# Row dispatch for the mixture-of-experts layers: a semaphore per top-k choice and a wait on the previous scatter of that choice

A Trainium2 kernel in raw Bass, reviewed for correctness before it was run.

## The reference

~~~python
import numpy as np
import jax
import jax.numpy as jnp
def _softmax(x, axis=-1):
    return jax.nn.softmax(x, axis=axis)
def _gelu(x):
    return jax.nn.gelu(x, approximate=True)
def _silu(x):
    return jax.nn.silu(x)
def _sigmoid(x):
    return jax.nn.sigmoid(x)
def _layernorm(x, axis=-1, eps=1e-05):
    m = jnp.mean(x, axis=axis, keepdims=True)
    v = jnp.var(x, axis=axis, keepdims=True)
    return (x - m) / jnp.sqrt(v + eps)
def _scatter_add(tgt, idx, src, axis=0):
    return tgt.at[idx].add(src)
def _segment_sum(src, seg, n):
    return jax.ops.segment_sum(src, seg, n)
kernel_name = 'mk_macaron_d1_jaxref_r8_90f061'
def setup_inputs(seed: int=0):
    np.random.seed(seed)
    _w = jnp.asarray
    def _L0_attn_setup():
        import jax, jax.numpy as jnp
        import numpy as np
        D_MODEL = 128
        EXPAND = 2
        HEADDIM = 64
        D_STATE = 128
        D_CONV = 4
        D_INNER = EXPAND * D_MODEL
        NHEADS = D_INNER // HEADDIM
        CONV_DIM = D_INNER + 2 * D_STATE
        EPS = 1e-05
        def _causal_depthwise_conv(u, w, b):
            B, L, C = u.shape
            up = jnp.pad(u, ((0, 0), (D_CONV - 1, 0), (0, 0)))
            y = b
            for k in range(D_CONV):
                y = y + up[:, k:k + L, :] * w[:, k]
            return y
        def _rms(v):
            return v * jax.lax.rsqrt(jnp.mean(v * v, axis=-1, keepdims=True) + EPS)
        key = jax.random.key(seed)
        ks = jax.random.split(key, 8)
        d_in_proj = 2 * D_INNER + 2 * D_STATE + NHEADS
        x = jax.random.normal(ks[0], (2, 256, D_MODEL), jnp.float32)
        W_in = jax.random.normal(ks[1], (D_MODEL, d_in_proj), jnp.float32) * D_MODEL ** (-0.5)
        conv_w = jax.random.normal(ks[2], (CONV_DIM, D_CONV), jnp.float32) * 0.2
        conv_b = jnp.zeros((CONV_DIM,), jnp.float32)
        dt = jnp.exp(jax.random.uniform(ks[3], (NHEADS,), jnp.float32, minval=np.log(0.001), maxval=np.log(0.1)))
        dt_bias = dt + jnp.log(-jnp.expm1(-dt))
        A_log = jnp.log(jax.random.uniform(ks[4], (NHEADS,), jnp.float32, minval=1.0, maxval=16.0))
        D = jnp.ones((NHEADS,), jnp.float32)
        norm_w = jnp.ones((D_INNER,), jnp.float32)
        W_out = jax.random.normal(ks[5], (D_INNER, D_MODEL), jnp.float32) * D_INNER ** (-0.5)
        return dict(x=x, W_in=W_in, conv_w=conv_w, conv_b=conv_b, dt_bias=dt_bias, A_log=A_log, D=D, norm_w=norm_w, W_out=W_out)
    _L0_attn_in = _L0_attn_setup()
    def _L0_ffn_setup():
        import jax, jax.numpy as jnp
        import numpy as np
        TOP_K = 2
        key = jax.random.key(seed)
        k0, k1, k2, k3, k4 = jax.random.split(key, 5)
        B, S, D, H, E = (4, 256, 128, 256, 8)
        x = jax.random.normal(k0, (B, S, D), dtype=jnp.float32)
        router_w = jax.random.normal(k1, (E, D), dtype=jnp.float32) * D ** (-0.5)
        w_gate = jax.random.normal(k2, (E, D, H), dtype=jnp.float32) * D ** (-0.5)
        w_up = jax.random.normal(k3, (E, D, H), dtype=jnp.float32) * D ** (-0.5)
        w_down = jax.random.normal(k4, (E, H, D), dtype=jnp.float32) * H ** (-0.5)
        return {'x': x, 'router_w': router_w, 'w_gate': w_gate, 'w_up': w_up, 'w_down': w_down}
    _L0_ffn_in = _L0_ffn_setup()
    _d = {'L0_attn_x': _L0_attn_in['x'], 'L0_attn_W_in': _L0_attn_in['W_in'], 'L0_attn_conv_w': _L0_attn_in['conv_w'], 'L0_attn_conv_b': _L0_attn_in['conv_b'], 'L0_attn_dt_bias': _L0_attn_in['dt_bias'], 'L0_attn_A_log': _L0_attn_in['A_log'], 'L0_attn_D': _L0_attn_in['D'], 'L0_attn_norm_w': _L0_attn_in['norm_w'], 'L0_attn_W_out': _L0_attn_in['W_out'], 'L0_ffn_router_w': _L0_ffn_in['router_w'], 'L0_ffn_w_gate': _L0_ffn_in['w_gate'], 'L0_ffn_w_up': _L0_ffn_in['w_up'], 'L0_ffn_w_down': _L0_ffn_in['w_down']}
    _x0 = _d['L0_attn_x']
    _d['L0_attn_x'] = jax.random.normal(jax.random.fold_in(jax.random.key(seed), 1), (8, 1024, 128), dtype=_x0.dtype)
    del _x0
    return _d
def reference(L0_attn_x, L0_attn_W_in, L0_attn_conv_w, L0_attn_conv_b, L0_attn_dt_bias, L0_attn_A_log, L0_attn_D, L0_attn_norm_w, L0_attn_W_out, L0_ffn_router_w, L0_ffn_w_gate, L0_ffn_w_up, L0_ffn_w_down):
    def _L0_attn_ref(x, W_in, conv_w, conv_b, dt_bias, A_log, D, norm_w, W_out):
        import jax, jax.numpy as jnp
        import numpy as np
        D_MODEL = 128
        EXPAND = 2
        HEADDIM = 64
        D_STATE = 128
        D_CONV = 4
        D_INNER = EXPAND * D_MODEL
        NHEADS = D_INNER // HEADDIM
        CONV_DIM = D_INNER + 2 * D_STATE
        EPS = 1e-05
        def _causal_depthwise_conv(u, w, b):
            B, L, C = u.shape
            up = jnp.pad(u, ((0, 0), (D_CONV - 1, 0), (0, 0)))
            y = b
            for k in range(D_CONV):
                y = y + up[:, k:k + L, :] * w[:, k]
            return y
        def _rms(v):
            return v * jax.lax.rsqrt(jnp.mean(v * v, axis=-1, keepdims=True) + EPS)
        b, l, _ = x.shape
        zxbcdt = x @ W_in
        z = zxbcdt[..., :D_INNER]
        xBC = zxbcdt[..., D_INNER:D_INNER + CONV_DIM]
        dt = jax.nn.softplus(zxbcdt[..., -NHEADS:] + dt_bias)
        xBC = jax.nn.silu(_causal_depthwise_conv(xBC, conv_w, conv_b))
        xs = xBC[..., :D_INNER].reshape(b, l, NHEADS, HEADDIM)
        Bm = xBC[..., D_INNER:D_INNER + D_STATE]
        Cm = xBC[..., D_INNER + D_STATE:]
        A = -jnp.exp(A_log)
        decay = jnp.exp(dt * A)
        def step(h, inp):
            dec_t, dt_t, x_t, B_t, C_t = inp
            h = h * dec_t[:, :, None, None] + (dt_t[:, :, None] * x_t)[..., None] * B_t[:, None, None, :]
            y_t = jnp.einsum('bhpn,bn->bhp', h, C_t)
            return (h, y_t)
        h0 = jnp.zeros((b, NHEADS, HEADDIM, D_STATE), x.dtype)
        xs_t = (decay.transpose(1, 0, 2), dt.transpose(1, 0, 2), xs.transpose(1, 0, 2, 3), Bm.transpose(1, 0, 2), Cm.transpose(1, 0, 2))
        _, ys = jax.lax.scan(step, h0, xs_t)
        y = ys.transpose(1, 0, 2, 3) + D[None, None, :, None] * xs
        y = y.reshape(b, l, D_INNER)
        y = _rms(y * jax.nn.silu(z)) * norm_w
        out = y @ W_out
        return _rms(out) + x
    def _L0_ffn_ref(x, router_w, w_gate, w_up, w_down):
        import jax, jax.numpy as jnp
        import numpy as np
        TOP_K = 2
        B, S, D = x.shape
        E = router_w.shape[0]
        xt = x.reshape(-1, D)
        logits = xt @ router_w.T
        topk_vals, topk_idx = jax.lax.top_k(logits, TOP_K)
        g = jax.nn.sigmoid(topk_vals)
        g = g / (g.sum(axis=-1, keepdims=True) + 1e-10)
        out = jnp.zeros_like(xt)
        for e in range(E):
            ge = jnp.sum(jnp.where(topk_idx == e, g, jnp.zeros_like(g)), axis=-1)
            h = jax.nn.silu(xt @ w_gate[e]) * (xt @ w_up[e])
            out = out + ge[:, None] * (h @ w_down[e])
        return out.reshape(B, S, D)
    x = L0_attn_x
    x = x + 0.5 * _L0_ffn_ref(_layernorm(x, axis=-1), L0_ffn_router_w, L0_ffn_w_gate, L0_ffn_w_up, L0_ffn_w_down)
    x = x + _L0_attn_ref(_layernorm(x, axis=-1), L0_attn_W_in, L0_attn_conv_w, L0_attn_conv_b, L0_attn_dt_bias, L0_attn_A_log, L0_attn_D, L0_attn_norm_w, L0_attn_W_out)
    x = x + 0.5 * _L0_ffn_ref(_layernorm(x, axis=-1), L0_ffn_router_w, L0_ffn_w_gate, L0_ffn_w_up, L0_ffn_w_down)
    return x
_drawn_inputs = setup_inputs
def setup_inputs(seed=0):
    import zlib
    import numpy as np
    out = dict(_drawn_inputs(seed))
    spreads = {'L0_attn_conv_b': (0.0, 0.1), 'L0_attn_D': (1.0, 0.2), 'L0_attn_norm_w': (1.0, 0.2)}
    factors = {'L0_attn_A_log': 52.552}
    for name, (base, spread) in spreads.items():
        noise = np.random.default_rng([zlib.crc32(name.encode()), seed]).standard_normal(out[name].shape)
        drawn = base * np.exp(spread * noise) if base else spread * noise
        out[name] = jnp.asarray(drawn.astype(out[name].dtype))
    for name, factor in factors.items():
        out[name] = (out[name] * factor).astype(out[name].dtype)
    return out
~~~

## The kernel before

This version passed the check below.

Parts that the change does not touch are left out, as marked.

~~~python
import concourse.bass as bass
from concourse import mybir
from contextlib import ExitStack
P = 128
D = 128
BATCH, SEQ = 8, 1024
N = BATCH * SEQ
TILES = N // P
E = 8
H = 256
XB = 4
T = 512
HALF = TILES // 2
SLOTS = N // T + E - 1
REGION = N // 2 + T
WROW = 2 * H + 2 * D
LN_EPS = 1e-5
INNER = 2 * D
HEADS, HD = 4, 64
STATE = 128
CONV = INNER + 2 * STATE
CH = CONV // P
CONV_K = 4
ZW = INNER + HEADS
CT = SEQ // P
FLOOR = -110.0
# ... lines 27 to 30 left out
ALU = mybir.AluOpType
ACT = mybir.ActivationFunctionType
AX = mybir.AxisListType
# ... lines 34 to 43 left out
def build(nc, io, out):
    ctx = ExitStack()
    with ctx:
        def sb(name, shape, dt=fp32):
            return ctx.enter_context(nc.sbuf_tensor(name, shape, dt))
        def sem(name):
            return ctx.enter_context(nc.semaphore(name))
        banks = [ctx.enter_context(nc.psum_tensor(f"bank{i}", [P, 512], fp32)) for i in range(8)]
# ... lines 52 to 74 left out
        w_dram = nc.dram_tensor("w_split", (E * P, 2 * WROW), fp32, kind="Internal").ap()
        xd_dram = [nc.dram_tensor(f"x_dispatched{h}", (E * REGION, D), fp32, kind="Internal").ap() for h in range(2)]
        yd_dram = [nc.dram_tensor(f"y_dispatched{h}", (SLOTS * T, D), fp32, kind="Internal").ap() for h in range(2)]
# ... lines 78 to 108 left out
        class MixerWeights:
            STEPS = CONV_K + 2
# ... lines 111 to 149 left out
        class Setup:
# ... lines 151 to 181 left out
            def dve(self, dve, e):
# ... lines 183 to 186 left out
                nc.vector.tensor_copy(w[:, 0:WROW], self.w_raw[:, e % 2, :]).then_inc(self.s_high, 1)
                dve.wait_ge(self.s_high, e + 1)
                nc.vector.tensor_tensor(w[:, WROW:], self.w_raw[:, e % 2, :], w[:, 0:WROW].bitcast(fp32),
                                        ALU.subtract).then_inc(self.s_split, 1)
            def pool(self, pool):
                c = Chain(pool, sem("constants_chain"))
                nc.gpsimd.memset(ones[:], 1.0)
                nc.gpsimd.memset(ones_bf[:], 1.0)
                nc.gpsimd.memset(ident[:], 0.0)
                nc.gpsimd.memset(earlier8[:], 1.0)
                nc.gpsimd.memset(zeros[:], 0.0)
                c(nc.gpsimd.memset(region_step[:], float(REGION)))
                up = dict(pattern=[[1, P]], base=0, channel_multiplier=-1, fill=0.0)
                down = dict(pattern=[[-1, P]], base=0, channel_multiplier=1)
                nc.gpsimd.affine_select(out=ident[:], in_=ident[:], compare_op=ALU.not_equal, fill=1.0, **down)
                nc.gpsimd.affine_select(out=before_bf[:], in_=ones_bf[:], compare_op=ALU.is_gt, **up)
                nc.gpsimd.affine_select(out=upto[:], in_=ones[:], compare_op=ALU.is_ge, **up)
                nc.gpsimd.affine_select(out=after[:], in_=ones[:], compare_op=ALU.is_gt, fill=0.0, **down)
                nc.gpsimd.affine_select(out=earlier8[:], in_=earlier8[:], compare_op=ALU.is_gt,
                                        pattern=[[1, E], [-1, E]], base=0, channel_multiplier=0, fill=0.0)
                nc.gpsimd.memset(region_step[:, 0:1], 0.0)
                for to, pattern, base in ((rank8, [[-1, E]], E), (thresh, [[T, N // 2 // T]], 0), (slot_no, [[1, SLOTS]], 0),
                                          (region, [[REGION, E]], 0)):
                    last = nc.gpsimd.iota(to[:], pattern=pattern, base=base, channel_multiplier=0,
                                          allow_small_or_imprecise_dtypes=True)
                c(last)
                pool.sem_inc(self.s_const, 1)
        gate = sb("gate", [P, 2, TILES])
        slots_used = sb("slots_used", [P, 2], i32)
        slot_at = sb("slot_at", [P, 2, 2, SLOTS], i32)
        row = [sb("row1", [P, TILES], i32), sb("row2", [P, TILES], i32)]
        row_y = [sb("row_y1", [P, TILES], i32), sb("row_y2", [P, TILES], i32)]
        def rsqrt(c, r, v, tmp):
            c(nc.vector.tensor_scalar(r.bitcast(i32), v.bitcast(i32), -0.5, float(0x5F3759DF), ALU.mult, ALU.add))
            for _ in range(3):
                c(nc.vector.tensor_tensor(tmp, r, r, ALU.mult))
                c(nc.vector.scalar_tensor_tensor(out=tmp, in0=tmp, scalar=-0.5, in1=v, op0=ALU.mult, op1=ALU.mult))
                c(nc.vector.scalar_tensor_tensor(out=r, in0=tmp, scalar=1.5, in1=r, op0=ALU.add, op1=ALU.mult))
        def scatter(t, sent):
            for k in range(2):
                nc.gpsimd.indirect_dma_start(out=xd_dram[t // HALF], in_=xn_sb[:, t, :], in_offset=None,
                                             out_offset=bass.IndirectOffsetOnAxis(ap=row[k][:, t:t + 1], axis=0)
                                             ).then_inc(sent, 16)
        def gather(t, to, back):
            for k in range(2):
                nc.gpsimd.indirect_dma_start(out=to[k][:], out_offset=None, in_=yd_dram[t // HALF],
                                             in_offset=bass.IndirectOffsetOnAxis(ap=row_y[k][:, t:t + 1], axis=0)
                                             ).then_inc(back, 16)
        class Combine:
            s_back = [sem(f"rows_back{i}") for i in range(4)]
            s_one = sem("first_added")
            s_both = sem("both_added")
            def __init__(self, tb, layer):
                self.shift = TILES * layer
                self.y_in = [[tb(f"y_in{i}{k}", [P, D]) for k in range(2)] for i in range(4)]
            def wait_done(self, eng, tiles):
                eng.wait_ge(self.s_both, tiles + self.shift)
            def pool(self, pool, t):
                n = t + self.shift
                if n >= 4:
                    pool.wait_ge(self.s_both, n - 3)
                gather(t, self.y_in[n % 4], self.s_back[n % 4])
            def dve(self, dve, t):
                n = t + self.shift
                dve.wait_ge(self.s_back[n % 4], 32 * (n // 4 + 1))
                y = self.y_in[n % 4]
                nc.vector.scalar_tensor_tensor(out=x_sb[:, t, :], in0=y[0][:], scalar=gate[:, 0, t:t + 1],
                                               in1=x_sb[:, t, :], op0=ALU.mult, op1=ALU.add).then_inc(self.s_one, 1)
                dve.wait_ge(self.s_one, n + 1)
                nc.vector.scalar_tensor_tensor(out=x_sb[:, t, :], in0=y[1][:], scalar=gate[:, 1, t:t + 1],
                                               in1=x_sb[:, t, :], op0=ALU.mult, op1=ALU.add).then_inc(self.s_both, 1)
        G = 16
        XG = G // 4
        Q = TILES // G
        QH = Q // 2
        ROUTED = Q - 1
        def router(tag, tb):
            stats = tb("stats", [P, 2, G, 6])
            mv = tb("mv", [P, 2, G, 2])
            var = tb("var", [P, G])
            rstd = tb("rstd", [P, 2, G])
# ... lines 268 to 270 left out
            sel = tb("sel", [P, 2, TILES, E])
            best = tb("best", [P, 2, TILES])
            gsum = tb("gsum", [P, TILES])
            work = tb("work", [P, G, E])
            work2 = tb("work2", [P, G])
            selb = [tb(f"selb{i}", [P, G, E], bf16) for i in range(2)]
            carry = [tb(f"carry{i}", [P, E], bf16) for i in range(2)]
            tsum = tb("tsum", [P, E])
            at = tb("at", [P, G, E])
            cmp8t = tb("cmp8t", [P, E, N // 2 // T])
            need = tb("need", [P, E])
            total = tb("total", [P, 1])
            count = tb("count", [P, E])
            cmp8 = tb("cmp8", [P, E, E])
            first = tb("first", [P, E])
            offset = tb("offset", [P, E])
            step = tb("step", [P, E])
            cmpslot = tb("cmpslot", [P, SLOTS, E])
            slotf = tb("slotf", [P, 2, SLOTS])
            pad_at = tb("pad_at", [P, 2, E], i32)
            big = tb("big", [P, HALF, E])
            big2 = tb("big2", [P, HALF])
            s_ms = sem(f"{tag}_moments")
            s_xn = sem(f"{tag}_normed")
            s_tr = sem(f"{tag}_transposed")
            s_xT = sem(f"{tag}_xT_in_sbuf")
            s_lg = sem(f"{tag}_logits_made")
            s_ch = sem(f"{tag}_chain")
            s_gt = sem(f"{tag}_sigmoid")
            s_lread = sem(f"{tag}_logits_read")
            s_cread = sem(f"{tag}_counts_read")
            s_selb = sem(f"{tag}_selected")
            s_cnt = sem(f"{tag}_counted")
            s_row = sem(f"{tag}_rows_known")
            s_total = sem(f"{tag}_totals")
            s_tread = sem(f"{tag}_totals_read")
            s_pad = sem(f"{tag}_pads_known")
            s_pw = sem(f"{tag}_pads_written")
            s_sent = sem(f"{tag}_rows_sent")
            class Router:
                signals = dict(chain=s_ch, logits_read=s_lread, counts_read=s_cread, turned_read=s_xT, rows=s_row,
                               chosen=s_selb, sigmoid=s_gt, pads=s_pad, pads_written=s_pw, sent=s_sent, total_read=s_tread)
                chained = 0
                xT = None
                @staticmethod
                def stats(dve, c, q, tiles):
                    if q >= 2:
                        dve.wait_ge(s_xn, XG * (q - 1))
                    for j in tiles:
                        last = nc.vector.bn_stats(stats[:, q % 2, j, :], x_sb[:, G * q + j, :])
                    c(last)
                @staticmethod
                def moments(dve, c, q):
                    i = q % 2
                    for j in range(G):
                        last = nc.vector.bn_aggr(mv[:, i, j, :], stats[:, i, j, :])
                    c(last)
                    c(nc.vector.tensor_scalar(var[:], mv[:, i, :, 1], LN_EPS, None, ALU.add))
                    rsqrt(c, rstd[:, i, :], var[:], ntmp[:])
                    nc.vector.scalar_tensor_tensor(out=shift[:, i, :], in0=mv[:, i, :, 0], scalar=-1.0,
                                                   in1=rstd[:, i, :], op0=ALU.mult, op1=ALU.mult).then_inc(s_ms, 1)
                @staticmethod
                def choose(dve, c, q, bank):
                    i = q % 2
                    tiles = slice(G * q, G * q + G)
                    full = [P, G, E]
                    dve.wait_ge(s_lg, q + 1)
                    nc.vector.tensor_copy(logit[:], bank[:, 0:G * E].rearrange("p (j e) -> p j e", e=E)).then_inc(s_lread, 1)
                    dve.wait_ge(s_lread, q + 1)
                    for k in range(2):
                        c(nc.vector.tensor_reduce(best[:, k, tiles], logit[:], AX.X, ALU.max))
                        c(nc.vector.tensor_tensor(work[:], logit[:], bc(best[:, k, tiles].unsqueeze(2), full), ALU.is_equal))
                        c(nc.vector.tensor_tensor(work[:], work[:], bc(rank8[:].unsqueeze(1), full), ALU.mult))
                        c(nc.vector.tensor_reduce(work2[:], work[:], AX.X, ALU.max))
                        c(nc.vector.tensor_tensor(sel[:, k, tiles, :], work[:], bc(work2[:].unsqueeze(2), full), ALU.is_equal))
                        if k == 0:
                            c(nc.vector.scalar_tensor_tensor(out=logit[:], in0=sel[:, 0, tiles, :], scalar=-3e38,
# ... lines 348 to 371 left out
                def slots(dve, c, h, bank):
# ... lines 373 to 399 left out
                    c(nc.vector.tensor_copy(slot_at[:, h, :, :], slotf[:]))
                    full = [P, HALF, E]
                    tiles = slice(HALF * h, HALF * h + HALF)
                    for k in range(2):
                        c(nc.vector.tensor_tensor(big[:], sel[:, k, tiles, :], bc(offset[:].unsqueeze(1), full), ALU.mult))
# ... lines 405 to 439 left out
                    last.then_inc(s_lg, 1)
                @staticmethod
                def counts(pe, q, bank):
                    pe.wait_ge(s_selb, q + 1)
                    if q >= 2:
                        pe.wait_ge(s_cread, q - 1)
                    s = selb[q % 2]
                    out3 = bank[:, 0:G * E]
                    pe.matmul(out3, before_bf[:], s[:].rearrange("p t e -> p (t e)"), start=True, stop=False)
                    if q % QH:
                        pe.matmul(out3.rearrange("p (t e) -> p t e", e=E), ones_bf[:],
                                  bc(carry[q % 2][:].unsqueeze(1), [P, G, E]), start=False, stop=False)
                    for j in range(G - 1):
                        last = pe.matmul(bank[:, (j + 1) * E:G * E].rearrange("p (t e) -> p t e", e=E), ones_bf[:],
                                         bc(s[:, j:j + 1, :], [P, G - 1 - j, E]), start=False, stop=(j == G - 2))
                    last.then_inc(s_cnt, 1)
                @staticmethod
                def total(pe, h, bank):
                    pe.wait_ge(s_row, QH * (h + 1))
                    pe.matmul(bank[:, G * E:G * E + E], ones_bf[:], carry[QH * (h + 1) % 2][:], start=True,
                              stop=True).then_inc(s_total, 1)
                @staticmethod
                def gates(dve, c):
                    dve.wait_ge(s_gt, 1)
                    c(nc.vector.tensor_tensor(gsum[:], gate[:, 0, :], gate[:, 1, :], ALU.add))
                    c(nc.vector.tensor_scalar(gsum[:], gsum[:], 1e-10, None, ALU.add))
                    c(nc.vector.reciprocal(gsum[:], gsum[:]))
                    for k in range(2):
                        c(nc.vector.scalar_tensor_tensor(out=gate[:, k, :], in0=gate[:, k, :], scalar=0.5, in1=gsum[:],
                                                         op0=ALU.mult, op1=ALU.mult))
                @staticmethod
                def sigmoid(act):
                    act.wait_ge(s_selb, Q)
                    nc.scalar.activation(gate[:], best[:], ACT.Sigmoid).then_inc(s_gt, 1)
                @staticmethod
                def scatter(pool, t):
                    if t % G == 0:
                        pool.wait_ge(s_row, t // G + 1)
                    scatter(t, s_sent)
                @staticmethod
                def pads(sp, h):
                    sp.wait_ge(s_pad, h + 1)
                    for e in range(E):
                        at_e = sp.value_load(pad_at[0:1, h, e:e + 1], min_val=0, max_val=E * REGION - T)
                        sp.dma_start(xd_dram[h][ds(at_e, T), :].rearrange("(p j) d -> p (j d)", p=P),
                                     zeros[:]).then_inc(s_pw, 16)
            return Router
        def route(r, tb, setup, start=0):
            b_x, b_l, b_p = banks[0:4], banks[4:6], banks[6:8]
            r.xT = [tb(f"xT{i}", [D, G * P]) for i in range(2)]
            with nc.Block() as block:
                @block.vector
                def _(dve):
                    c = Chain(dve, r.signals["chain"], r.chained)
                    for q in range(start, min(start + 2, Q)):
                        if setup:
                            dve.wait_ge(setup.s_x[q], 32)
                        r.stats(dve, c, q, range(G))
                        r.moments(dve, c, q)
                    if setup:
                        dve.wait_ge(setup.s_const, 1)
                    if start >= QH:
                        r.slots(dve, c, 0, b_p[0])
                    for q in range(start, Q):
                        r.choose(dve, c, q, b_l[q % 2])
                        if q == start:
                            r.place(dve, c, q, b_p[q % 2])
                        if q + 2 < Q:
                            if setup:
                                dve.wait_ge(setup.s_x[q + 2], 32)
                            r.stats(dve, c, q + 2, range(G))
                            r.moments(dve, c, q + 2)
                        if q > start:
                            r.place(dve, c, q, b_p[q % 2])
                        if setup:
                            for e in range(E // Q * q, E // Q * (q + 1)):
                                setup.dve(dve, e)
# ... lines 517 to 547 left out
                            setup.act(act, e)
                    r.sigmoid(act)
                    if setup:
                        setup.act_end(act)
                @block.tensor
                def _(pe):
                    def turn(q):
                        for h in range(XG):
                            r.turn(pe, q, h, b_x[h])
                    if setup:
                        pe.wait_ge(setup.s_const, 1)
                        pe.wait_ge(setup.s_rw, 16)
                    if start >= QH:
                        r.total(pe, 0, b_p[0])
                    turn(start)
                    r.logits(pe, start, b_l[start % 2])
                    if start + 1 < Q:
                        turn(start + 1)
                    for q in range(start, Q):
                        if q == start:
                            r.counts(pe, q, b_p[q % 2])
                        if q + 1 < Q:
                            r.logits(pe, q + 1, b_l[(q + 1) % 2])
                        if q > start:
                            if q == QH:
                                pe.wait_ge(r.signals["total_read"], 1)
                            r.counts(pe, q, b_p[q % 2])
                        if q % QH == QH - 1:
                            r.total(pe, q // QH, b_p[0])
                        if q + 2 < Q:
                            turn(q + 2)
                @block.gpsimd
                def _(pool):
                    if setup:
                        setup.pool(pool)
                    if start == 0:
                        for t in range(HALF):
                            r.scatter(pool, t)
                    pool.wait_ge(r.signals["sent"], 16 * 2 * HALF)
                @block.sync
                def _(sp):
                    if setup:
                        setup.sp(sp)
                    for h in range(2):
                        r.pads(sp, h)
                    sp.wait_ge(r.signals["pads_written"], 16 * 2 * E)
        def experts(tag, besides):
            with ExitStack() as tmp:
                experts_in(tag, besides, lambda name, shape, dt=fp32: tmp.enter_context(nc.sbuf_tensor(f"{tag}_{name}", shape, dt)))
        def experts_in(tag, besides, tb):
            w_slot = [tb(f"w_slot{i}", [P, 2 * WROW], f32r) for i in range(3)]
            xr = [tb(f"xr{i}", [P, 4, D]) for i in range(XB)]
            xh = [tb(f"xh{i}", [D, T], f32r) for i in range(2)]
            xl = [tb(f"xl{i}", [D, T], f32r) for i in range(2)]
            sg = [tb(f"sg{i}", [P, T]) for i in range(2)]
            hf = [tb(f"hf{i}", [P, T]) for i in range(2)]
            hh = [[tb(f"hh{i}{c}", [P, T], f32r) for c in range(2)] for i in range(2)]
            hl = [[tb(f"hl{i}{c}", [P, T], f32r) for c in range(2)] for i in range(2)]
            oT = [tb(f"oT{i}", [D, T]) for i in range(2)]
            yr = [tb(f"yr{i}", [P, 4, D]) for i in range(2)]
            s_w = [sem(f"{tag}_weights_in{i}") for i in range(3)]
            s_xr = [sem(f"{tag}_rows_in{i}") for i in range(XB)]
            s_tr = sem(f"{tag}_x_turned")
            s_xh = sem(f"{tag}_x_high")
            s_xl = sem(f"{tag}_x_low")
            s_gu = sem(f"{tag}_gate_up")
            s_sg = sem(f"{tag}_silu")
            s_hf = sem(f"{tag}_hidden")
            s_hh = [sem(f"{tag}_hidden_high{c}") for c in range(2)]
            s_hl = sem(f"{tag}_hidden_low")
            s_dn = sem(f"{tag}_down")
            s_oT = sem(f"{tag}_down_copied")
            s_ot = sem(f"{tag}_out_turned")
            s_yr = sem(f"{tag}_out_rows")
            s_yo = [sem(f"{tag}_out_stored{i}") for i in range(2)]
            s_sent = sem(f"{tag}_rows_sent")
            combine = Combine(tb, int(tag == "f2"))
            yd = [y.rearrange("(t p j) d -> t p j d", p=P, j=4) for y in yd_dram]
            TOTAL = 2 * SLOTS
            MIN_SLOTS = N // T
            LAST = TOTAL - 1
            COMBINE = SLOTS + 4
            b_x, b_g, b_u, b_d, b_o = banks[0], banks[1:3], banks[3:5], banks[5], banks[6]
            class Used:
                def __init__(self, eng):
                    self.eng = eng
                    self.used = [eng.alloc_register(f"{tag}_used{h}") for h in range(2)]
                    for h in range(2):
                        eng.reg_load(self.used[h], slots_used[0:1, h:h + 1])
                def __call__(self, t, piece):
                    h, n = divmod(t, SLOTS)
                    if n < MIN_SLOTS:
                        piece(True)
                        return
                    with self.eng.If_cmp(self.used[h], n, "IS_GT"):
                        piece(True)
                    with self.eng.Else():
                        piece(False)
            with nc.Block() as block:
                @block.sync
                def _(sp):
                    used = Used(sp)
                    def load(t, real):
                        h, n = divmod(t, SLOTS)
                        s = t % XB
                        if t >= XB:
                            sp.wait_ge(s_tr, t - XB + 1)
                        if t == SLOTS:
                            sp.wait_ge(s_sent, 16 * 2 * HALF)
                        if real:
                            at = sp.value_load(slot_at[0:1, h, 1, n:n + 1], min_val=0, max_val=E * REGION - T)
                            sp.dma_start(xr[s][:], xd_dram[h][ds(at, T), :].rearrange("(p j) d -> p j d", p=P)).then_inc(s_xr[s], 16)
                        else:
                            sp.sem_inc(s_xr[s], 16)
                    def load_weights(t, real):
                        h, n = divmod(t, SLOTS)
                        if t >= 3:
                            sp.wait_ge(s_dn, t - 2)
                        if real:
                            at = sp.value_load(slot_at[0:1, h, 0, n:n + 1], min_val=0, max_val=(E - 1) * P)
                            sp.dma_start(w_slot[t % 3][:].bitcast(fp32), w_dram[ds(at, P), :]).then_inc(s_w[t % 3], 16)
                        else:
                            sp.sem_inc(s_w[t % 3], 16)
                    def store(t, real):
                        sp.wait_ge(s_yr, t + 1)
                        if t >= 2:
                            sp.wait_ge(s_yo[t % 2], 16 * (t // 2))
                        of = yr[t % 2][:] if real else zeros[:].rearrange("p (j d) -> p j d", d=D)
                        sp.dma_start(yd[t // SLOTS][t % SLOTS], of).then_inc(s_yo[t % 2], 16)
                    for t in range(XB):
                        load(t, True)
                        if t < 3:
                            load_weights(t, True)
                    for t in range(XB, TOTAL + XB + 2):
                        if t < TOTAL:
                            used(t, lambda real: load(t, real))
                        if t - 1 < TOTAL:
                            used(t - 1, lambda real: load_weights(t - 1, real))
                        if t >= XB + 2:
                            used(t - XB - 2, lambda real: store(t - XB - 2, real))
                    for s in range(2):
                        sp.wait_ge(s_yo[s], 16 * ((TOTAL + 1 - s) // 2))
                @block.gpsimd
                def _(pool):
                    for t in range(HALF, TILES):
                        scatter(t, s_sent)
                    pool.wait_ge(s_sent, 16 * 2 * HALF)
                    for s in range(2):
                        pool.wait_ge(s_yo[s], 16 * ((SLOTS + 1 - s) // 2))
                    for t in range(HALF):
                        combine.pool(pool, t)
                @block.tensor
                def _(pe):
                    def skip(bank, signal):
                        pe.matmul(bank[0:E, 0:E], rw_sb[:], rw_sb[:], start=True, stop=True).then_inc(signal, 1)
                    def turn(t, real=True):
                        s = t % XB
                        pe.wait_ge(s_xr[s], 16 * (t // XB + 1))
                        if not isinstance(t, int) or t >= 1:
                            pe.wait_ge(s_xl, t)
                        if not real:
                            skip(b_x, s_tr)
                            return
                        for j in range(4):
                            last = pe.transpose(b_x[:, j * P:(j + 1) * P], xr[s][:, j, :], ident[:])
                        last.then_inc(s_tr, 1)
                    def gate_up(t, s, later, real):
                        w = w_slot[t % 3]
                        pe.wait_ge(s_w[t % 3], 16 * (t // 3 + 1))
                        pe.wait_ge(s_xl, t + 1)
                        for c in range(2):
                            if later:
                                pe.wait_ge(s_hf, 2 * t - 1 + c)
                            if not real:
                                skip(b_g[c], s_gu)
                                continue
                            for bank, at in ((b_g[c], c * P), (b_u[c], H + c * P)):
                                high, low = w[:, at:at + P], w[:, WROW + at:WROW + at + P]
                                pe.matmul(bank[:], high, xh[s][:], start=True, stop=False)
                                pe.matmul(bank[:], high, xl[s][:], start=False, stop=False)
                                last = pe.matmul(bank[:], low, xh[s][:], start=False, stop=True)
                            last.then_inc(s_gu, 1)
                    def down(t, s, later, real):
                        w = w_slot[t % 3]
                        if later:
# ... lines 733 to 818 left out
                def _(dve):
# ... lines 820 to 845 left out
                    for t in range(TOTAL):
# ... lines 847 to 850 left out
                        if besides and 2 <= t < 2 + besides.STEPS:
                            besides.dve(dve, t - 2)
                        if 0 <= t - COMBINE < HALF // 2:
                            for n in range(2):
                                combine.dve(dve, 2 * (t - COMBINE) + n)
                    combine.wait_done(dve, HALF)
                    if besides:
                        ln_chain = Chain(dve, norms.s_chain)
# ... lines 859 to 863 left out
        def mixer(tmp, r):
            def tb(name, shape, dt=fp32):
                return tmp.enter_context(nc.sbuf_tensor(name, shape, dt))
# ... lines 867 to 932 left out
            B = BATCH
            groups = [(k, h) for h in range(2) for k in range(CH)]
            CONVS = [[(1, 3)], [(1, 4)], [(1, 5)], [(1, 6)], [(1, 7)], [], [(2, 0), (2, 1)], [(2, 2)]]
            EARLY = (2, 0)
            ZSTEPS = CT // 2
            STATS, MOMENTS, NORM, TURN = (4, 6), 7, 8, 9
            LOGITS = [14] * (ROUTED - 1) + [13]
            COUNTS = [16] * (ROUTED - 1) + [15]
            SCATTER = 17
            FREE = TILES - 2 * CT + 5
# ... lines 943 to 946 left out
            AHEAD = 2 * CT + 4
            with nc.Block() as block:
                @block.gpsimd
                def _(pool):
                    nc.gpsimd.memset(xTb[0][:, 0:4].bitcast(fp32), 0.0).then_inc(s_zz, 1)
                    nc.gpsimd.memset(xTb[1][:, 0:4].bitcast(fp32), 0.0).then_inc(s_zz, 1)
                    def mask(t):
                        b, c = divmod(t, CT)
                        pool.wait_ge(s_da, b + 1)
                        if t >= 2:
                            pool.wait_ge(s_sg, t - 1)
                        nc.gpsimd.tensor_tensor(dam[t % 2][:], bc(da[b % 2][:, c, :].unsqueeze(2), [P, HEADS, P]),
                                                bc(upto[:].unsqueeze(1), [P, HEADS, P]), ALU.mult).then_inc(s_dm, 1)
                    def skip(t):
                        pool.wait_ge(s_tc, t + 1)
                        if t >= 2:
                            pool.wait_ge(s_y, t - 1)
                        nc.gpsimd.tensor_tensor(xsd[t % 2][:], tok[t % 2][:, 0:INNER].rearrange("p (h d) -> p h d", d=HD),
                                                bc(d_skip[:].unsqueeze(2), [P, HEADS, HD]), ALU.mult).then_inc(s_xd, 1)
                    mask(0)
                    skip(0)
                    for t in range(TILES):
                        if t + 1 < TILES:
                            mask(t + 1)
                            skip(t + 1)
                        if HALF <= t + AHEAD + 2 < TILES:
                            combine.pool(pool, t + AHEAD + 2)
                        if 0 <= since(t, 0, SCATTER) < HALF:
                            r.scatter(pool, since(t, 0, SCATTER))
                    for n in range(since(TILES, 0, SCATTER), HALF):
                        r.scatter(pool, n)
                @block.tensor
                def _(pe):
# ... lines 980 to 1087 left out
                    for t in range(TILES):
# ... lines 1089 to 1113 left out
                        for q in range(ROUTED):
                            h = since(t, q, TURN)
                            if 0 <= h < XG:
                                g_bank_free(pe)
                                r.turn(pe, q, h, b_g)
                                g_read[0] = (r.signals["turned_read"], XG * q + h + 1)
                            if since(t, q, LOGITS[q]) == 0:
                                g_bank_free(pe)
                                r.logits(pe, q, b_g)
                                g_read[0] = (r.signals["logits_read"], q + 1)
                            if since(t, q, COUNTS[q]) == 0:
                                g_bank_free(pe)
                                r.counts(pe, q, b_g)
                                g_read[0] = (r.signals["counts_read"], q + 1)
                    turn_y(TILES - 1)
                    project(TILES - 1)
# ... lines 1130 to 1238 left out
                def _(dve):
                    ch = Chain(dve, norms.s_chain, norms.chained)
                    rc = Chain(dve, r.signals["chain"])
                    def residual(t):
                        if t >= HALF:
                            combine.dve(dve, t)
                            combine.wait_done(dve, t + 1)
# ... lines 1246 to 1381 left out
        def last_combine():
            combine = Combine(lambda name, shape: sb(f"c2_{name}", shape), 1)
            s_out = sem("c2_stored")
            with nc.Block() as block:
                @block.gpsimd
                def _(pool):
                    for t in range(HALF, TILES):
                        combine.pool(pool, t)
                @block.vector
                def _(dve):
                    for t in range(HALF, TILES):
                        combine.dve(dve, t)
                @block.sync
# ... lines 1395 to 1400 left out
        with ExitStack() as tmp:
            mixer_weights = MixerWeights(lambda name, shape, dt=fp32: tmp.enter_context(nc.sbuf_tensor(name, shape, dt)))
            with ExitStack() as inner:
                tb = lambda name, shape, dt=fp32: inner.enter_context(nc.sbuf_tensor(f"r1_{name}", shape, dt))
                route(router("r1", tb), tb, Setup(tb))
            experts("f1", mixer_weights)
        with ExitStack() as tmp:
            r2 = router("r2", lambda name, shape, dt=fp32: tmp.enter_context(nc.sbuf_tensor(f"r2_{name}", shape, dt)))
            with ExitStack() as inner:
                mixer(inner, r2)
            route(r2, lambda name, shape: tmp.enter_context(nc.sbuf_tensor(f"r2_{name}", shape, fp32)), None, ROUTED)
        experts("f2", None)
        last_combine()
_INS = ['x', 'router_wT', 'w_gate', 'w_up', 'w_down', 'W_in', 'conv_wT', 'conv_bT', 'dt_bias', 'A_log', 'D', 'norm_wT', 'W_out']
def kernel(**inputs):
# ... lines 1416 to 1426 left out
    for name in _INS:
        a = np.ascontiguousarray(given[name])
        arrays[f"in_{name}_dram"] = a
        io[name] = nc.dram_tensor(f"in_{name}_dram", a.shape, mybir.dt.from_np(a.dtype), kind="ExternalInput").ap()
    out = nc.dram_tensor("out_dram", (N, D), fp32, kind="ExternalOutput").ap()
# ... lines 1432 to 1435 left out
~~~

## The change

The change bounds the number of indirect scatter DMAs that the Pool queue has in flight when normalised rows are sent to the dispatched buffers. Each of the two expert choices gets its own completion semaphore, and a scatter is issued only after the previous scatter of the same choice has landed, so at most two run at once. The consumers that waited for one combined count now wait for the full count on both semaphores. The same scheme serves the early half, sent by the router, and the late half, sent from the expert block.

~~~diff
--- before.py
+++ after.py
@@ -221,13 +221,15 @@
             for _ in range(3):
                 c(nc.vector.tensor_tensor(tmp, r, r, ALU.mult))
                 c(nc.vector.scalar_tensor_tensor(out=tmp, in0=tmp, scalar=-0.5, in1=v, op0=ALU.mult, op1=ALU.mult))
                 c(nc.vector.scalar_tensor_tensor(out=r, in0=tmp, scalar=1.5, in1=r, op0=ALU.add, op1=ALU.mult))
-        def scatter(t, sent):
+        def scatter(t, sent, before):
             for k in range(2):
+                if before:
+                    nc.gpsimd.wait_ge(sent[k], 16 * before)
                 nc.gpsimd.indirect_dma_start(out=xd_dram[t // HALF], in_=xn_sb[:, t, :], in_offset=None,
                                              out_offset=bass.IndirectOffsetOnAxis(ap=row[k][:, t:t + 1], axis=0)
-                                             ).then_inc(sent, 16)
+                                             ).then_inc(sent[k], 16)
         def gather(t, to, back):
             for k in range(2):
                 nc.gpsimd.indirect_dma_start(out=to[k][:], out_offset=None, in_=yd_dram[t // HALF],
                                              in_offset=bass.IndirectOffsetOnAxis(ap=row_y[k][:, t:t + 1], axis=0)
@@ -305,9 +307,9 @@
             s_total = sem(f"{tag}_totals")
             s_tread = sem(f"{tag}_totals_read")
             s_pad = sem(f"{tag}_pads_known")
             s_pw = sem(f"{tag}_pads_written")
-            s_sent = sem(f"{tag}_rows_sent")
+            s_sent = [sem(f"{tag}_rows_sent{k}") for k in range(2)]
             class Router:
                 signals = dict(chain=s_ch, logits_read=s_lread, counts_read=s_cread, turned_read=s_xT, rows=s_row,
                                chosen=s_selb, sigmoid=s_gt, pads=s_pad, pads_written=s_pw, sent=s_sent, total_read=s_tread)
                 chained = 0
@@ -474,9 +476,9 @@
                 @staticmethod
                 def scatter(pool, t):
                     if t % G == 0:
                         pool.wait_ge(s_row, t // G + 1)
-                    scatter(t, s_sent)
+                    scatter(t, s_sent, t)
                 @staticmethod
                 def pads(sp, h):
                     sp.wait_ge(s_pad, h + 1)
                     for e in range(E):
@@ -582,9 +584,10 @@
                         setup.pool(pool)
                     if start == 0:
                         for t in range(HALF):
                             r.scatter(pool, t)
-                    pool.wait_ge(r.signals["sent"], 16 * 2 * HALF)
+                    for k in range(2):
+                        pool.wait_ge(r.signals["sent"][k], 16 * HALF)
                 @block.sync
                 def _(sp):
                     if setup:
                         setup.sp(sp)
@@ -619,9 +622,9 @@
             s_oT = sem(f"{tag}_down_copied")
             s_ot = sem(f"{tag}_out_turned")
             s_yr = sem(f"{tag}_out_rows")
             s_yo = [sem(f"{tag}_out_stored{i}") for i in range(2)]
-            s_sent = sem(f"{tag}_rows_sent")
+            s_sent = [sem(f"{tag}_late_rows_sent{k}") for k in range(2)]
             combine = Combine(tb, int(tag == "f2"))
             yd = [y.rearrange("(t p j) d -> t p j d", p=P, j=4) for y in yd_dram]
             TOTAL = 2 * SLOTS
             MIN_SLOTS = N // T
@@ -652,9 +655,10 @@
                         s = t % XB
                         if t >= XB:
                             sp.wait_ge(s_tr, t - XB + 1)
                         if t == SLOTS:
-                            sp.wait_ge(s_sent, 16 * 2 * HALF)
+                            for k in range(2):
+                                sp.wait_ge(s_sent[k], 16 * HALF)
                         if real:
                             at = sp.value_load(slot_at[0:1, h, 1, n:n + 1], min_val=0, max_val=E * REGION - T)
                             sp.dma_start(xr[s][:], xd_dram[h][ds(at, T), :].rearrange("(p j) d -> p j d", p=P)).then_inc(s_xr[s], 16)
                         else:
@@ -689,10 +693,11 @@
                         sp.wait_ge(s_yo[s], 16 * ((TOTAL + 1 - s) // 2))
                 @block.gpsimd
                 def _(pool):
                     for t in range(HALF, TILES):
-                        scatter(t, s_sent)
-                    pool.wait_ge(s_sent, 16 * 2 * HALF)
+                        scatter(t, s_sent, t - HALF)
+                    for k in range(2):
+                        pool.wait_ge(s_sent[k], 16 * HALF)
                     for s in range(2):
                         pool.wait_ge(s_yo[s], 16 * ((SLOTS + 1 - s) // 2))
                     for t in range(HALF):
                         combine.pool(pool, t)
~~~

## The check

The check is the build for the chip, then a run in the instruction-level simulator with its race detector on. The run must end, and the outputs must be finite and agree with the reference within bounds. The ways it can end:

A. it passes
B. a data race: two accesses to the same memory (SBUF, PSUM or DRAM) that nothing orders, a PSUM bank conflict among them
C. a semaphore race: a wait that different increments can meet, or an increment or clear that is not ordered with a wait and can change what the wait sees
D. deadlock or hang: instructions wait on each other for ever, whether the build finds the cycle, the simulator stops, or the run times out
E. NaN or inf turns up in an output or on the way
F. wrong values: finite, but they differ from the reference by more than the check allows
G. a read of memory that was never written or still holds another tile's data, or an access out of bounds
H. the build refuses the kernel: no space, an operand or instruction that the hardware rules do not allow, or a check of the builder such as low-precision accumulation
I. the chip stops the program with an error

## The review, before the run

The change touches only `scatter`, the `s_sent` semaphores and their waits. No buffer, shape, layout or arithmetic changes, so the risk lies in counts, ordering, missed users and resources.

**Counts, early half.** `TILES` is 64, `HALF` is 32. `r.scatter` calls `scatter(t, s_sent, t)`. At trip t, exactly t scatters have been issued on each `sent[k]`, and the wait is for `16 * t`. Trip 0 skips the wait through `if before:`. The last wait is 16*31 = 496, and the total after it is 512. `pool.wait_ge(r.signals["sent"][k], 16 * HALF)` asks for 512 on each. This matches.

**Counts, late half.** The loop runs t from 32 to 63 and passes `t - HALF`, so `before` runs from 0 to 31 on semaphores that belong to this expert block alone. Pool and SP both wait for 512 on each. The two layers make separate sets through `tag`, so nothing carries over. `Combine`, whose semaphores are shared by both layers, is untouched.

**Order in the mixer.** The count argument needs tiles 0, 1, 2, … in sequence. The main loop uses `since(t, 0, SCATTER)` and the tail starts at `since(TILES, 0, SCATTER)`. The definition of `since` is not shown. If it grows by one per tile, the calls are consecutive. The earlier version already needed each tile once to reach 1024. A skipped or reordered tile is the only way these waits could go wrong here.

**Deadlock.** Pool waits only for a DMA it issued itself, and an issued DMA needs nothing further from Pool's instruction stream. In the mixer this delays `mask` and `skip`, but no engine must act before the scatter lands. In the expert block Pool scatters before it waits on `s_yo`. SP needs both semaphores only at `t == SLOTS` (23). There n is 0, below `MIN_SLOTS` (16), so the wait sits outside any runtime branch.

**Semaphore race.** With the new wait, at most one DMA per semaphore is outstanding. The 16 partial increments of a later scatter therefore cannot satisfy a wait meant for an earlier one. This is the hazard that the Trainium skill, "DMA: Bandwidth & Descriptors", describes for two DMAs sharing a semaphore. The new intermediate waits would have been unsound on the old shared semaphore. On split semaphores they are sound.

**Data order.** `xd_dram[1]` is written by the late scatters and read by SP loads from slot 23 on. Both full counts come first, and SP issues in order. `xd_dram[0]` is covered by Pool's two waits at the end of `route`, before the expert block. `xn_sb` and `row[k]` have the same readers and final waits as before. The two choices of one tile stay unordered with each other, as in the passing version; they target different dispatch rows.

**Missed users.** The visible uses of `signals["sent"]` and both `s_sent` lists are converted, and both calls to `scatter` pass three arguments. An unconverted use in the omitted mixer lines would hand a list to a wait and stop the build. Nothing there evidently needs one, since `route` performs the final wait.

**Resources.** Four semaphores are added: one more in each of two routers and two expert blocks. Routers now hold 18 each and expert blocks 24 each, so 84, plus 6 for `Combine`. Setup and mixer ones are partly hidden; a generous guess keeps the total under 200, against the 256 on the core, of which some are reserved. The names `late_rows_sent0` and `late_rows_sent1` collide with no visible name.

**Builder form.** `nc.gpsimd.wait_ge` is called beside `nc.gpsimd.indirect_dma_start`, so it lands in the same Pool stream ahead of the DMA it guards.

**Numerics and uninitialised reads.** Unchanged. The run grows a little longer because scatters are throttled to two.

The place that deserves least trust is the mixer's scatter sequence, because `since` and part of the surrounding code are out of sight.

Chances: A 92%, B 1%, C 1.5%, D 1.5%, E 0.3%, F 0.5%, G 0.4%, H 2.5%, I 0.3%.

Forecast: A

## The result

The version passed the check. It also gave the right result on a Trainium2 chip.

## An earlier try

An earlier version of this change failed with a semaphore race:

~~~text
SemaphoreRace: Pool (I-1064) waits for semaphore $129 r1_rows_sent >= 16, which can be met by Pool (I-1058) (incremented it to 16) and also by Pool (I-1061) (incremented it to 32): on hardware the wait may pass after either.
~~~

From that version to this one:

~~~diff
--- before.py
+++ after.py
@@ -216,27 +216,25 @@
         slot_at = sb("slot_at", [P, 2, 2, SLOTS], i32)
         row = [sb("row1", [P, TILES], i32), sb("row2", [P, TILES], i32)]
         row_y = [sb("row_y1", [P, TILES], i32), sb("row_y2", [P, TILES], i32)]
         def rsqrt(c, r, v, tmp):
             c(nc.vector.tensor_scalar(r.bitcast(i32), v.bitcast(i32), -0.5, float(0x5F3759DF), ALU.mult, ALU.add))
             for _ in range(3):
                 c(nc.vector.tensor_tensor(tmp, r, r, ALU.mult))
                 c(nc.vector.scalar_tensor_tensor(out=tmp, in0=tmp, scalar=-0.5, in1=v, op0=ALU.mult, op1=ALU.mult))
                 c(nc.vector.scalar_tensor_tensor(out=r, in0=tmp, scalar=1.5, in1=r, op0=ALU.add, op1=ALU.mult))
-        IN_FLIGHT = 2
         def scatter(t, sent, before):
             for k in range(2):
-                n = before + k
-                if n >= IN_FLIGHT:
-                    nc.gpsimd.wait_ge(sent, 16 * (n - IN_FLIGHT + 1))
+                if before:
+                    nc.gpsimd.wait_ge(sent[k], 16 * before)
                 nc.gpsimd.indirect_dma_start(out=xd_dram[t // HALF], in_=xn_sb[:, t, :], in_offset=None,
                                              out_offset=bass.IndirectOffsetOnAxis(ap=row[k][:, t:t + 1], axis=0)
-                                             ).then_inc(sent, 16)
+                                             ).then_inc(sent[k], 16)
         def gather(t, to, back):
             for k in range(2):
                 nc.gpsimd.indirect_dma_start(out=to[k][:], out_offset=None, in_=yd_dram[t // HALF],
                                              in_offset=bass.IndirectOffsetOnAxis(ap=row_y[k][:, t:t + 1], axis=0)
                                              ).then_inc(back, 16)
         class Combine:
             s_back = [sem(f"rows_back{i}") for i in range(4)]
             s_one = sem("first_added")
             s_both = sem("both_added")
@@ -304,19 +302,19 @@
             s_lread = sem(f"{tag}_logits_read")
             s_cread = sem(f"{tag}_counts_read")
             s_selb = sem(f"{tag}_selected")
             s_cnt = sem(f"{tag}_counted")
             s_row = sem(f"{tag}_rows_known")
             s_total = sem(f"{tag}_totals")
             s_tread = sem(f"{tag}_totals_read")
             s_pad = sem(f"{tag}_pads_known")
             s_pw = sem(f"{tag}_pads_written")
-            s_sent = sem(f"{tag}_rows_sent")
+            s_sent = [sem(f"{tag}_rows_sent{k}") for k in range(2)]
             class Router:
                 signals = dict(chain=s_ch, logits_read=s_lread, counts_read=s_cread, turned_read=s_xT, rows=s_row,
                                chosen=s_selb, sigmoid=s_gt, pads=s_pad, pads_written=s_pw, sent=s_sent, total_read=s_tread)
                 chained = 0
                 xT = None
                 @staticmethod
                 def stats(dve, c, q, tiles):
                     if q >= 2:
                         dve.wait_ge(s_xn, XG * (q - 1))
@@ -473,19 +471,19 @@
                                                          op0=ALU.mult, op1=ALU.mult))
                 @staticmethod
                 def sigmoid(act):
                     act.wait_ge(s_selb, Q)
                     nc.scalar.activation(gate[:], best[:], ACT.Sigmoid).then_inc(s_gt, 1)
                 @staticmethod
                 def scatter(pool, t):
                     if t % G == 0:
                         pool.wait_ge(s_row, t // G + 1)
-                    scatter(t, s_sent, 2 * t)
+                    scatter(t, s_sent, t)
                 @staticmethod
                 def pads(sp, h):
                     sp.wait_ge(s_pad, h + 1)
                     for e in range(E):
                         at_e = sp.value_load(pad_at[0:1, h, e:e + 1], min_val=0, max_val=E * REGION - T)
                         sp.dma_start(xd_dram[h][ds(at_e, T), :].rearrange("(p j) d -> p (j d)", p=P),
                                      zeros[:]).then_inc(s_pw, 16)
             return Router
         def route(r, tb, setup, start=0):
@@ -581,19 +579,20 @@
                         if q + 2 < Q:
                             turn(q + 2)
                 @block.gpsimd
                 def _(pool):
                     if setup:
                         setup.pool(pool)
                     if start == 0:
                         for t in range(HALF):
                             r.scatter(pool, t)
-                    pool.wait_ge(r.signals["sent"], 16 * 2 * HALF)
+                    for k in range(2):
+                        pool.wait_ge(r.signals["sent"][k], 16 * HALF)
                 @block.sync
                 def _(sp):
                     if setup:
                         setup.sp(sp)
                     for h in range(2):
                         r.pads(sp, h)
                     sp.wait_ge(r.signals["pads_written"], 16 * 2 * E)
         def experts(tag, besides):
             with ExitStack() as tmp:
@@ -618,19 +617,19 @@
             s_sg = sem(f"{tag}_silu")
             s_hf = sem(f"{tag}_hidden")
             s_hh = [sem(f"{tag}_hidden_high{c}") for c in range(2)]
             s_hl = sem(f"{tag}_hidden_low")
             s_dn = sem(f"{tag}_down")
             s_oT = sem(f"{tag}_down_copied")
             s_ot = sem(f"{tag}_out_turned")
             s_yr = sem(f"{tag}_out_rows")
             s_yo = [sem(f"{tag}_out_stored{i}") for i in range(2)]
-            s_sent = sem(f"{tag}_rows_sent")
+            s_sent = [sem(f"{tag}_late_rows_sent{k}") for k in range(2)]
             combine = Combine(tb, int(tag == "f2"))
             yd = [y.rearrange("(t p j) d -> t p j d", p=P, j=4) for y in yd_dram]
             TOTAL = 2 * SLOTS
             MIN_SLOTS = N // T
             LAST = TOTAL - 1
             COMBINE = SLOTS + 4
             b_x, b_g, b_u, b_d, b_o = banks[0], banks[1:3], banks[3:5], banks[5], banks[6]
             class Used:
                 def __init__(self, eng):
@@ -651,19 +650,20 @@
                 @block.sync
                 def _(sp):
                     used = Used(sp)
                     def load(t, real):
                         h, n = divmod(t, SLOTS)
                         s = t % XB
                         if t >= XB:
                             sp.wait_ge(s_tr, t - XB + 1)
                         if t == SLOTS:
-                            sp.wait_ge(s_sent, 16 * 2 * HALF)
+                            for k in range(2):
+                                sp.wait_ge(s_sent[k], 16 * HALF)
                         if real:
                             at = sp.value_load(slot_at[0:1, h, 1, n:n + 1], min_val=0, max_val=E * REGION - T)
                             sp.dma_start(xr[s][:], xd_dram[h][ds(at, T), :].rearrange("(p j) d -> p j d", p=P)).then_inc(s_xr[s], 16)
                         else:
                             sp.sem_inc(s_xr[s], 16)
                     def load_weights(t, real):
                         h, n = divmod(t, SLOTS)
                         if t >= 3:
                             sp.wait_ge(s_dn, t - 2)
@@ -688,20 +688,21 @@
                         if t - 1 < TOTAL:
                             used(t - 1, lambda real: load_weights(t - 1, real))
                         if t >= XB + 2:
                             used(t - XB - 2, lambda real: store(t - XB - 2, real))
                     for s in range(2):
                         sp.wait_ge(s_yo[s], 16 * ((TOTAL + 1 - s) // 2))
                 @block.gpsimd
                 def _(pool):
                     for t in range(HALF, TILES):
-                        scatter(t, s_sent, 2 * (t - HALF))
-                    pool.wait_ge(s_sent, 16 * 2 * HALF)
+                        scatter(t, s_sent, t - HALF)
+                    for k in range(2):
+                        pool.wait_ge(s_sent[k], 16 * HALF)
                     for s in range(2):
                         pool.wait_ge(s_yo[s], 16 * ((SLOTS + 1 - s) // 2))
                     for t in range(HALF):
                         combine.pool(pool, t)
                 @block.tensor
                 def _(pe):
                     def skip(bank, signal):
                         pe.matmul(bank[0:E, 0:E], rw_sb[:], rw_sb[:], start=True, stop=True).then_inc(signal, 1)
                     def turn(t, real=True):
~~~

## Why

The change adds intermediate waits to a stream of scatter DMAs, and the earlier try shows how that can fail. With one shared semaphore and `IN_FLIGHT = 2`, `n = before + k` numbered the scatters 0, 1, 2, … . The first wait came at n = 2, which is t = 1, k = 0, and asked for `16 * (n - IN_FLIGHT + 1)` = 16.

Scatters 0 and 1 had both been issued by then, worth 32 in all. A value of 16 did not say which of the two had landed. The tool reports this: a Pool wait on `r1_rows_sent >= 16` can be met by I-1058 or by I-1061. The Trainium skill, "DMA: Bandwidth & Descriptors", adds that the 16 arrives as separate increments from up to 16 engines. The count could therefore also be a mixture of both DMAs.

**The waits inside `scatter`.** In the passing version `nc.gpsimd.wait_ge(sent[k], 16 * before)` runs when exactly `before` scatters have been issued on `sent[k]`. It asks for every increment that can exist at that moment, so no smaller set of those DMAs can meet it. After it, one more scatter is issued on that semaphore. Each semaphore thus has at most one scatter outstanding, and the pair at most two. Two is also the limit that `IN_FLIGHT = 2` aimed at in the earlier try.

**The early half.** `scatter(t, s_sent, t)` gives waits from 16 at t = 1 to 496 at t = 31. The total is then 512 per choice, which `pool.wait_ge(r.signals["sent"][k], 16 * HALF)` requires.

**The late half.** `scatter(t, s_sent, t - HALF)` restarts the count on semaphores of the expert block's own. SP's loads from `xd_dram[1]` begin at `t == SLOTS`, after waits for 512 on both semaphores. Pool waits for the same totals. Final waits for a total were already sound on the shared semaphore: the version before, which had only those, passed.

**Slips that would have broken it (none was run):**
- Passing `t` in the late half. The first late trip, t = 32, would wait for 512 before issuing its own scatter. All increments come from scatters behind that wait in Pool's own order, so Pool would wait for ever.
- Keeping `16 * 2 * HALF` on either split semaphore. That asks for 1024 where only 512 come.
- Waiting for `16 * (before - 1)`. Two scatters of one choice could be outstanding, and the earlier race would return on each semaphore.

**Same-tile scatters.** The two choices of one tile remain unordered with each other, as in the version before. The check's race detector raised nothing there.

**What the evidence does not settle.** The two tries differ only in the semaphore split and the waits that go with it, so the cause of the race is well fixed. In the second layer the count also needs the mixer to call `r.scatter` with tiles in order. The definition of `since` is left out above, so the passing run supports that point, while the printed code does not prove it. No timing is shown, so whether the limit helps is open.

## On a chip

The version also gave the right result on a Trainium2 chip, but that result cannot cover every order in which DMA engines may finish. The argument for the other orders rests on the code, which waits for all increments issued so far on the semaphore, and on the Trainium skill's "DMA: Bandwidth & Descriptors", which says that only the full count means the data has landed. No chip run of the earlier try is shown, so whether it would have given wrong values there is open.

## The review in hindsight

The forecast was right. The step that decided it was "at most one DMA per semaphore is outstanding", joined to the count that at trip t exactly t scatters have been issued on each `sent[k]`. The review also wrote that "The new intermediate waits would have been unsound on the old shared semaphore". The earlier try put intermediate waits, with other targets, on one shared semaphore, and the tool rejected it as a semaphore race.

The totals of 512 on each semaphore, the restart through `t - HALF`, and the wait at `t == SLOTS` outside any runtime branch were all worked out with numbers from the code. The doubt about the mixer's tile order was fair, because `since` is left out, and the review said so. No real flaw shows in the result.

## What to carry to other kernels

When an intermediate wait is added to a stream of DMAs, count how many DMAs on that semaphore can be in flight at the wait. If the target is less than all the increments issued so far, different DMAs in flight may meet it, and the wait then does not show that a particular one of them has landed. Give each in-flight slot its own semaphore and, before the next DMA on it, wait for everything issued on it so far. Then recount every final wait, since the totals per semaphore change with the split.
